# A change to a kernel

A Trainium2 kernel in raw Bass. Each change is traced through the code before it is run; then its result is given, and at the end why.

## The inputs

From the reference program:

~~~python
kernel_name = 'mk_sandwich_d1_jaxref_r4_570d59'
_drawn_inputs = setup_inputs
def setup_inputs(seed: int=0):
    np.random.seed(seed)
    _w = jnp.asarray
    def _L0_attn_setup():
        import jax, jax.numpy as jnp
        import numpy as np
        B, N, DE, H, DH = (2, 256, 256, 16, 64)
        DK = H * DH
        MIN_EXP = -30.0
        EPS = 0.0001
        key = jax.random.key(seed)
        ks = jax.random.split(key, 8)
        def g(i, shape, sc=1.0):
            return jax.random.normal(ks[i], shape, jnp.float32) * sc
        freqs = 10000.0 ** (-np.arange(DH // 2, dtype=np.float64) / (DH // 2))
        omega = jnp.asarray(np.tile(freqs[None, :], (H, 1)), jnp.float32)
        return {'x': g(0, (B, N, DE)), 'Wq': g(1, (DE, 2 * DK), 1.0 / np.sqrt(DE)), 'Wk': g(2, (DE, 2 * DK), 1.0 / np.sqrt(DE)), 'Wv': g(3, (DE, 2 * DK), 1.0 / np.sqrt(DE)), 'Wo': g(4, (2 * DK, DE), 1.0 / np.sqrt(2 * DK)), 'omega': omega, 'mu_raw': g(5, (H,)) - 2.0, 'sigma_raw': g(6, (H,)), 'eta_raw': jnp.ones((H,), jnp.float32), 'gamma_raw': jnp.ones((H,), jnp.float32), 'tau': jnp.ones((H,), jnp.float32), 'nu_raw': jnp.ones((H,), jnp.float32) * 4.0}
    _L0_attn_in = _L0_attn_setup()
    def _L0_ffn_setup():
        import jax, jax.numpy as jnp
        import numpy as np
        DIM = 256
        HIDDEN = 768
        SCALE = 1.0 / 127.0
        def _dequant(w_int, dtype):
            return w_int.astype(dtype) * jnp.asarray(SCALE, dtype)
        key = jax.random.key(seed)
        k_x, k_g, k_u, k_d = jax.random.split(key, 4)
        x = jax.random.normal(k_x, (4, 512, DIM), dtype=jnp.float32)
        w_gate = jax.random.randint(k_g, (HIDDEN, DIM), -127, 128, dtype=jnp.int32)
        w_up = jax.random.randint(k_u, (HIDDEN, DIM), -127, 128, dtype=jnp.int32)
        w_down = jax.random.randint(k_d, (DIM, HIDDEN), -127, 128, dtype=jnp.int32)
        return {'x': x, 'w_gate': w_gate, 'w_up': w_up, 'w_down': w_down}
    _L0_ffn_in = _L0_ffn_setup()
    _d = {'L0_attn_x': _L0_attn_in['x'], 'L0_attn_Wq': _L0_attn_in['Wq'], 'L0_attn_Wk': _L0_attn_in['Wk'], 'L0_attn_Wv': _L0_attn_in['Wv'], 'L0_attn_Wo': _L0_attn_in['Wo'], 'L0_attn_omega': _L0_attn_in['omega'], 'L0_attn_mu_raw': _L0_attn_in['mu_raw'], 'L0_attn_sigma_raw': _L0_attn_in['sigma_raw'], 'L0_attn_eta_raw': _L0_attn_in['eta_raw'], 'L0_attn_gamma_raw': _L0_attn_in['gamma_raw'], 'L0_attn_tau': _L0_attn_in['tau'], 'L0_attn_nu_raw': _L0_attn_in['nu_raw'], 'L0_ffn_w_gate': _L0_ffn_in['w_gate'], 'L0_ffn_w_up': _L0_ffn_in['w_up'], 'L0_ffn_w_down': _L0_ffn_in['w_down']}
    _x0 = _d['L0_attn_x']
    _d['L0_attn_x'] = jax.random.normal(jax.random.fold_in(jax.random.key(seed), 1), (8, 512, 256), dtype=_x0.dtype)
    del _x0
    return _d
def setup_inputs(seed=0):
    import zlib
    import numpy as np
    out = dict(_drawn_inputs(seed))
    spreads = {'L0_attn_eta_raw': (1.0, 0.2),
     'L0_attn_gamma_raw': (1.0, 0.2),
     'L0_attn_tau': (1.0, 0.2),
     'L0_attn_nu_raw': (4.0, 0.2)}
    factors = {}
    for name, (base, spread) in spreads.items():
        noise = np.random.default_rng([zlib.crc32(name.encode()), seed]).standard_normal(out[name].shape)
        drawn = base * np.exp(spread * noise) if base else spread * noise
        out[name] = jnp.asarray(drawn.astype(out[name].dtype))
    for name, factor in factors.items():
        out[name] = (out[name] * factor).astype(out[name].dtype)
    return out
~~~

## The kernel

This version passes the check below. Parts that the changes do not touch are left out, as marked.

~~~python
import math
from collections import namedtuple
from contextlib import ExitStack
import numpy as np
import concourse.bass as bass
from concourse import mybir
F32 = mybir.dt.float32
F32R = mybir.dt.float32r
I32 = mybir.dt.int32
ALU = mybir.AluOpType
ACT = mybir.ActivationFunctionType
It = namedtuple("It", "t half b par slot before behind b_before new opens")
B, N, D = 8, 512, 256
H, DH = 16, 64
DK = H * DH
HID = 768
P = 128
KT = D // P
NT = N // P
HH = 2
G = H // HH
FT = HID // P
W2 = HH * 2 * DH
EPS_LN = 1e-5
EPS_MU = 1e-4
MIN_EXP = -30.0
BIG = 1e18
SCALE = 1.0 / 127.0
MAGIC = 1.5 * 2.0 ** 23
VEC = N + P
E_T, VN_T, T3_T = range(3)
V_EXP, V_LN, V_TABLES = 17, 22, 30
V_ANGLE = [V_TABLES + 10 * k + 7 for k in range(4)]
V_ROPE = [V_TABLES + 10 * k + 10 for k in range(4)]
NCO = 22
TILES = tuple(range(NT - 1, -1, -1))
WS = sum(i + 1 for i in TILES) * P
POOL_SCALES = (0,)
def build(nc, x_d, wq_d, wk_d, wv_d, wo_d, omega_d, raw_d, tau_d, wg_d, wu_d, wd_d, out_d):
    ctx = ExitStack()
    with ctx:
        def sb(name, shape, dt=F32):
            return ctx.enter_context(nc.sbuf_tensor(name, shape, dt))
        def sem(name):
            return ctx.enter_context(nc.semaphore(name))
        def scratch(name, shape):
            return nc.dram_tensor(name, shape, F32, kind="Internal").ap()
# ... lines 48 to 58 left out
        xt = [sb(f"xt{i}", [P, KT, 2, N], F32R) for i in range(2)]
# ... lines 60 to 66 left out
        vt = sb("vt", [P, NT, HH * P])
# ... lines 68 to 94 left out
        def seq(s, k):
            return tabs[s][:, k:k + 2, :].rearrange("p a n -> p (a n)").rearrange("p (j n) -> p j n", j=NT)
# ... lines 97 to 101 left out
        def f_gate(r):
            return tabs[0][:, 6 + r % 2, :]
        def f_hid(r):
            return tabs[0][:, 8 + r % 2, :]
        def hpart(r, a):
            o = (r * 2 + a) * N
            return wt[:, :, :].rearrange("p a n -> p (a n)")[:, o:o + N]
        def bank(name):
            return ctx.enter_context(nc.psum_tensor(name, [P, N], F32))
        pa = [bank("pa0"), bank("pa1")]
        ps = [bank("ps0"), bank("ps1")]
        pp = [bank("pp0"), bank("pp1")]
        py = bank("py")
# ... lines 115 to 142 left out
        v_rdy = sem("v_rdy")
        s_rdy = sem("s_rdy")
        tr_rdy = sem("tr_rdy")
        av_rdy = sem("av_rdy")
# ... lines 147 to 149 left out
        v_act = sem("v_act")
        ln_act = sem("ln_act")
        ex_act = sem("ex_act")
        pt_act = sem("pt_act")
# ... lines 154 to 167 left out
        NPB = len(POOL_SCALES)
# ... lines 169 to 190 left out
        def counts(eng, t, pers):
            if isinstance(t, int):
                return {p: (t + 1) * p for p in pers}
            t = eng.snap(t + 1)
            return {p: eng.snap(t * p) if p > 1 else t for p in pers}
        def credit(eng, *pairs):
            for s, n in pairs:
                if n:
                    eng.sem_inc(s, n)
        def run_iterations(eng, body):
            def snap(v):
                return v if isinstance(v, int) else eng.snap(v)
            body(It(t=0, half=0, b=0, par=0, slot=0, before=None, behind=0, b_before=None, new=0, opens=None))
            def group(gg, par, last):
                t0, h0, g = gg * 2 * B + par * B, gg * B + par * B // 2, gg * 2 + par
                with eng.Fori(0, B // 2 - 1) as i:
                    for k in (1, 2):
                        body(It(t=snap(i * 2 + t0 + k), half=snap(i + h0 + k - 1), b=snap(i * 2 + k), par=par, slot=k % 2,
                                before=par, behind=par, b_before=snap(i * 2 + k - 1), new=None, opens=None))
                body(It(t=snap(t0 + B - 1), half=snap(h0 + B // 2 - 1), b=B - 1, par=par, slot=1, before=par,
                        behind=None if last else 1 - par, b_before=B - 2, new=None,
                        opens=None if last else snap(((g + 1) // 2 + 1) * 64 if isinstance(g, int) else (gg + (1 + par)) * 64)))
                if not last:
                    body(It(t=snap(t0 + B), half=snap(h0 + B // 2), b=0, par=1 - par, slot=0, before=par,
                            behind=1 - par, b_before=B - 1, new=snap(g + 1), opens=None))
# ... lines 216 to 220 left out
        def following(c):
            return {p: v + p for p, v in c.items()}
        def previous(c):
            return {p: v - p for p, v in c.items()}
        def tab(par, hh, k, lo=0, hi=N):
            return tabs[par][:, hh * 3 + k, lo:hi]
        def ropet(par, hh, k):
            return tabs[par][:, 3 * HH + hh * 2 + k, :]
        def wproj(par, m, kt, part, lo, hi):
            o = ((m * KT + kt) * 2 + part) * W2
            return wt[:, par, o + lo:o + hi]
        def width(n):
            return (TILES[n] + 1) * P
        def at(n):
            o = sum(width(k) for k in range(n))
            return slice(o, o + width(n))
        PARTS = ((0, 0), (0, 1), (1, 0))
        def split_views(m, s):
            stage = wt[:, (4 * m + s) % 2, 0:2048]
            raw = tabs[m % 2][:, 0:8, :].rearrange("p a n -> p (a n)")
            if m < 3:
                kt, gh = s // 2, s % 2
                out = stage.rearrange("p (g a h c d) -> p a c g h d", g=4, a=2, h=HH, c=2)
                for c in range(2):
                    o = kt * 2 * DK + c * DK + gh * DK // 2
                    yield out[:, 0, c], out[:, 1, c], raw[:, o:o + DK // 2].rearrange("p (g h d) -> p g h d", g=4, h=HH)
            else:
                out = stage.rearrange("p (h a n) -> p a h n", h=2 * HH, a=2)
                yield out[:, 0], out[:, 1], raw[:, s * 1024:(s + 1) * 1024].rearrange("p (h n) -> p h n", h=2 * HH)
# ... lines 250 to 265 left out
        def _(sp):
# ... lines 267 to 276 left out
            def load_raw(m):
                dst = tabs[m % 2][:, 0:8, :].rearrange("p a n -> p (a n)")
                if m < 3:
                    sp.dma_start(dst.rearrange("p (k n) -> p k n", k=KT), raws[m]).then_inc(raww[m % 2], 16)
                else:
                    for c in range(2):
                        sp.dma_start(dst[c * DH:(c + 1) * DH, :].rearrange("p (h n) -> p h n", h=H),
                                     wo_d[c * DK:(c + 1) * DK, :].rearrange("(h d) n -> d h n", d=DH)
                                     ).then_inc(raww[1], 16)
# ... lines 286 to 328 left out
            def x_load(b, s):
                src = x_d[b].rearrange("(j p) n -> p j n", p=P) if isinstance(b, int) else \
                    x_d[bass.ds(b, 1)].rearrange("b (j p) n -> p (b j) n", p=P)
                sp.dma_start(xraw[s], src).then_inc(x_in[s], 16)
            def x_store(b, s):
                dst = xs_d[b] if isinstance(b, int) else xs_d[bass.ds(b, 1)].rearrange("b p n -> (b p) n")
                sp.dma_start(dst, xt[s][:, :, :, :].rearrange("p k s n -> p (k s n)").bitcast(F32)).then_inc(x_out[s], 16)
            with sp.Fori(0, B // 2 - 1) as i:
                off = [sp.snap(i * 2 + s) for s in range(2)]
# ... lines 338 to 356 left out
            def load_group(g, par):
                one = (lambda d: d[g] if isinstance(g, int) else d[bass.ds(g, 1)])
                def flat(d, pat, pat1):
                    return one(d).rearrange(pat if isinstance(g, int) else pat1)
                sp.dma_start(tabs[par][:, 0:3 * HH, :], flat(tab_d, "p h k n -> p (h k) n", "g p h k n -> (g p) (h k) n")).then_inc(grp[par], 16)
                sp.dma_start(tabs[par][:, 3 * HH:5 * HH, :], flat(rope_d, "p h k n -> p (h k) n", "g p h k n -> (g p) (h k) n")).then_inc(grp[par], 16)
                sp.dma_start(wt[:, par, :].bitcast(F32), flat(ws_d, "p r -> p r", "g p r -> (g p) r")).then_inc(grp[par], 16)
                sp.dma_start(wot[:, par, :].bitcast(F32), flat(wos_d, "p r -> p r", "g p r -> (g p) r")).then_inc(grp[par], 16)
            def load_x(b, s):
                src = xs_d[b] if isinstance(b, int) else xs_d[bass.ds(b, 1)].rearrange("b p n -> (b p) n")
                sp.dma_start(xt[s][:, :, :, :].rearrange("p k s n -> p (k s n)").bitcast(F32), src).then_inc(xt_in[s], 16)
            load_group(0, 0)
            load_x(0, 0)
            load_x(1, 1)
            load_group(1, 1)
            def sequences(t0, last):
                with sp.Fori(0, B // 2 - 1) as i:
                    for s in range(2):
                        nb = sp.snap(i * 2 + s + 2)
                        v = sp.snap((i * 2 + (t0 + (s + 1))) * 2 + 2)
                        sp.wait_ge(v_rdy, v)
                        load_x(nb, s)
                if not last:
                    for s in range(2):
                        v = (t0 + (B - 1 + s)) * 2 + 2
                        sp.wait_ge(v_rdy, v if isinstance(v, int) else sp.snap(v))
                        load_x(s, s)
            def refill(g, par, t0):
                v8, v2, vb = t0 * 8 + 8, t0 * 2 + 2, t0 * (2 * NPB) + 2 * NPB
                if not isinstance(t0, int):
                    v8, v2 = sp.snap(v8), sp.snap(v2)
                    vb = sp.snap(vb) if NPB else 0
                sp.wait_ge(f_dve, v8)
                sp.wait_ge(ek_pool, v8)
                if NPB:
                    sp.wait_ge(b_pool, vb)
                sp.wait_ge(o_rdy, v2)
                load_group(g, par)
# ... lines 395 to 405 left out
            def f_load(b, s):
                src = x_d[b].rearrange("(j p) n -> p j n", p=P) if isinstance(b, int) else \
                    x_d[bass.ds(b, 1)].rearrange("b (j p) n -> p (b j) n", p=P)
                sp.dma_start(f_xin[s], src).then_inc(f_x[s], 16)
            def f_store(b, s):
                dst = out_d[b].rearrange("(j p) n -> p j n", p=P) if isinstance(b, int) else \
                    out_d[bass.ds(b, 1)].rearrange("b (j p) n -> p (b j) n", p=P)
                sp.dma_start(dst, f_outs[s]).then_inc(f_out[s], 16)
# ... lines 414 to 432 left out
        def _(pool):
# ... lines 434 to 444 left out
            def root(chain, v, mark):
                pool.wait_ge(chain, v)
                pool.tensor_tensor(rstd[:, :], rstd[:, :], mhalf[:, :], ALU.pow).then_inc(mark, 1)
# ... lines 448 to 453 left out
            def rope_sin(c, hh, par):
                for m in range(2):
                    pool.wait_ge(pa_act, c[6] + 3 * hh + m + 1)
                    pool.wait_ge(rope, c[4] + 2 * hh + m + 1 - 2)
                    pool.tensor_tensor(swt[:, 2 + m, :], swt[:, m, :], ropet(par, hh, 1), ALU.mult).then_inc(t2_pool, 1)
            def decay_norm(c, hh, n, par):
                i, m = n % 2, 4 * hh + n
                w = width(n)
                if n == 0:
                    pool.wait_ge(pa_act, c[6] + 3 * hh + 3)
                pool.wait_ge(a_dve, c[8] + m + 1 - 2)
                pool.tensor_tensor(ek[:, i, 0:w], tab(par, hh, E_T, N - w), qkb[:, 3 * hh + 2, 0:w],
                                   ALU.mult).then_inc(ek_pool, 1)
            def times_decay(c, hh, n, par):
                m, w = 4 * hh + n, width(n)
                pool.wait_ge(a_dve, c[8] + m + 1)
                pool.tensor_tensor(lg[:, hh, at(n)], lg[:, hh, at(n)], tab(par, hh, E_T, N - w), ALU.mult).then_inc(b_pool, 1)
            def ahead(c, hh, par):
                rope_sin(c, hh, par)
                decay_norm(c, hh, 0, par)
                decay_norm(c, hh, 1, par)
            def unit(c, hh, par):
                for n in POOL_SCALES:
                    times_decay(c, hh, n, par)
                decay_norm(c, hh, 2, par)
                decay_norm(c, hh, 3, par)
            def body(it):
                c = counts(pool, it.t, (8, 6, 4))
                unit(c, 0, it.par)
                ahead(c, 1, it.par)
                unit(c, 1, it.par)
                if it.behind is not None:
                    if it.opens is not None:
                        pool.wait_ge(grp[it.behind], it.opens)
                    ahead(following(c), 0, it.behind)
            pool.wait_ge(grp[0], 64)
# ... lines 490 to 492 left out
            def hidden_low(c, r):
                pool.wait_ge(f_hh, c[FT] + r + 1)
                if r == 0:
                    pool.wait_ge(f_dn, c[2])
                pool.tensor_tensor(hpart(r, 1), f_hid(r), hpart(r, 0).bitcast(F32), ALU.subtract).then_inc(f_hl, 1)
            def f_body(b, nxt):
                c = counts(pool, b, (FT, 8, 4, 2))
                hidden_low(c, 0)
                if nxt:
                    root(f_ln, c[8] + 8 + 3, f_root)
                hidden_low(c, 1)
                if nxt:
                    root(f_ln, c[8] + 8 + 8, f_root)
                for r in range(2, FT):
                    hidden_low(c, r)
                root(f_l3, c[4] + 3, f_rootb)
# ... lines 509 to 514 left out
        def _(pe):
# ... lines 516 to 526 left out
            with pe.Fori(0, B // 2) as i:
                for s in range(2):
# ... lines 529 to 531 left out
                    for kt in range(KT):
# ... lines 533 to 537 left out
                        last.then_inc(x_tr, 1)
            def project(half, c, hh, par, slot, m):
                if hh == 0 and m == 0:
                    v = (half + 1) * 16
                    pe.wait_ge(xt_in[slot], v if isinstance(v, int) else pe.snap(v))
                pe.wait_ge(pa_dve if m else pa_act, c[6] + 3 * hh)
                n = 0
                for kt in range(KT):
                    for a, b in PARTS:
                        last = mm(pa[m][:, :], wproj(par, m, kt, a, hh * P, (hh + 1) * P), xt[slot][:, kt, b, :],
                                  start=(n == 0), stop=(n == 3 * KT - 1))
                        n += 1
                last.then_inc(proj, 1)
            def norm_k(c, hh):
                pe.wait_ge(pa_act, c[6] + 3 * hh + 2)
                pe.wait_ge(pa_dve, c[6] + 3 * hh + 1)
                mm(pa[0][:, :], ones[:, :], sq[:, 1, :], start=True, stop=True).then_inc(proj, 1)
            def norm_q(c, hh):
                pe.wait_ge(pa_dve, c[6] + 3 * hh + 2)
                for i in range(NT):
                    last = mm(pa[1][:, i:i + 1], sq[:, 0, i * P:(i + 1) * P], ones[:, 0:1], start=True, stop=True)
                last.then_inc(proj, 1)
            def values(c, par, slot):
                for half in range(2):
                    if half == 0:
                        pe.wait_ge(pt_act, c[8])
                    for jj in range(2):
                        j = 2 * half + jj
                        n = 0
                        for kt in range(KT):
                            for a, b in PARTS:
                                last = mm(pp[half][:, jj * W2:(jj + 1) * W2], xt[slot][:, kt, a, j * P:(j + 1) * P],
                                          wproj(par, 2, kt, b, 0, W2), start=(n == 0), stop=(n == 3 * KT - 1))
                                n += 1
                    last.then_inc(v_rdy, 1)
            def scores(c, hh, n):
                i, m = n % 2, 4 * hh + n
                w = width(n)
                if n == 0:
                    pe.wait_ge(rope, c[4] + 2 * hh + 2)
                pe.wait_ge(a_dve, c[8] + m + 1 - 2)
                mm(ps[i][:, 0:w], qkb[:, 3 * hh, TILES[n] * P:(TILES[n] + 1) * P], qkb[:, 3 * hh + 1, 0:w],
                   start=True, stop=True).then_inc(s_rdy, 1)
            def turn(c, hh, n):
                i, m = n % 2, 4 * hh + n
                pe.wait_ge(ex_act, c[8] + m + 1)
                if hh == 0 and n < 2:
                    pe.wait_ge(v_act, c[2] + n + 1)
                else:
                    pe.wait_ge(pt_act, c[8] + m + 1 - 2)
                for j in range(TILES[n] + 1):
                    o = at(n).start + j * P
                    last = pe.transpose(pp[i][:, j * P:(j + 1) * P], pr[:, hh, o:o + P], ident[:, :])
                last.then_inc(tr_rdy, 1)
            def attend(c, hh, n):
                i, m = n % 2, 4 * hh + n
                I = TILES[n]
                pe.wait_ge(pt_act, c[8] + m + 1)
                if n == 0:
                    pe.wait_ge(v_act, c[2] + 2)
                    if hh == 0:
                        pe.wait_ge(acc_dve, c[2] + 2 - 2)
                    pe.wait_ge(y_dve, c[2] + hh + 1 - 1)
                for j in range(I + 1):
                    last = mm(py[:, I * P:(I + 1) * P], pt[:, i, j * P:(j + 1) * P], vt[:, j, hh * P:(hh + 1) * P],
                              start=(j == 0), stop=(j == I))
                last.then_inc(av_rdy, 1)
            def turn_y(c, hh):
                pe.wait_ge(y_dve, c[2] + hh + 1)
                if hh == 0:
                    pe.wait_ge(acc_dve, c[2] + 1 - 2)
                else:
                    pe.wait_ge(yl_dve, c[2] + 1)
                for j in range(NT):
                    last = pe.transpose(po[:, j * P:(j + 1) * P], ysb[:, j, :], ident[:, :])
                last.then_inc(yt_rdy, 1)
            def out_project(c, par):
                pe.wait_ge(yl_dve, c[2] + 2)
                for half, dst in enumerate((po, py)):
                    for jj in range(2):
                        j = 2 * half + jj
                        n = 0
                        for hh in range(HH):
                            for a, b in PARTS:
                                last = mm(dst[:, jj * D:(jj + 1) * D], yhl[:, hh, a, j * P:(j + 1) * P],
                                          wot[:, par, (hh * 2 + b) * D:(hh * 2 + b + 1) * D],
                                          start=(n == 0), stop=(n == 3 * HH - 1))
                                n += 1
                    last.then_inc(o_rdy, 1)
            PERS = (8, 6, 4, 2)
            def body(it):
                c = counts(pe, it.t, PERS)
                cp, cn = previous(c), following(c)
                old = it.before is not None
                scores(c, 0, 0)
                scores(c, 0, 1)
                if old:
                    turn(cp, 0, 0)
                    turn(cp, 0, 1)
                project(it.half, c, 1, it.par, it.slot, 0)
                scores(c, 0, 2)
                if old:
                    attend(cp, 0, 0)
                    turn(cp, 0, 2)
                    attend(cp, 0, 1)
                scores(c, 0, 3)
                project(it.half, c, 1, it.par, it.slot, 1)
                if old:
                    turn(cp, 0, 3)
                    attend(cp, 0, 2)
                    turn(cp, 1, 0)
                    attend(cp, 0, 3)
                    turn(cp, 1, 1)
                norm_k(c, 1)
                norm_q(c, 1)
                if old:
                    attend(cp, 1, 0)
                    turn(cp, 1, 2)
                    turn_y(cp, 0)
                    attend(cp, 1, 1)
                    turn(cp, 1, 3)
                    attend(cp, 1, 2)
                    attend(cp, 1, 3)
                scores(c, 1, 0)
                scores(c, 1, 1)
                if it.opens is not None:
                    pe.wait_ge(grp[it.behind], it.opens)
                nxt = it.behind is not None
                half = it.half + it.slot
                if nxt:
                    project(half, cn, 0, it.behind, 1 - it.slot, 0)
                if old:
                    turn_y(cp, 1)
                scores(c, 1, 2)
                if nxt:
                    project(half, cn, 0, it.behind, 1 - it.slot, 1)
                scores(c, 1, 3)
                values(c, it.par, it.slot)
                if nxt:
                    norm_k(cn, 0)
                    norm_q(cn, 0)
                if old:
                    out_project(cp, it.before)
            pe.wait_ge(grp[0], 64)
            c0 = counts(pe, 0, PERS)
            project(0, c0, 0, 0, 0, 0)
            project(0, c0, 0, 0, 0, 1)
            norm_k(c0, 0)
            norm_q(c0, 0)
            run_iterations(pe, body)
            c = counts(pe, G * B - 1, PERS)
            for hh in range(HH):
                for n in range(NT):
                    turn(c, hh, n)
                    attend(c, hh, n)
                turn_y(c, hh)
            out_project(c, 1)
            credit(pe, (f_tr, 2), (f_g, FT), (f_u, FT), (f_dn, 2))
            def f_transposes(c, s):
                pe.wait_ge(f_norm, c[1] + 2)
                for kt in range(KT):
                    pe.wait_ge(f_hi, c[2] + kt + 1 - 2)
                    pe.wait_ge(f_lo, c[2] + kt + 1 - 2)
                    for j in range(NT):
                        last = pe.transpose(pp[kt][:, j * P:(j + 1) * P], f_nrm[:, j, kt * P:(kt + 1) * P], ident[:, :])
                    last.then_inc(f_tr, 1)
# ... lines 704 to 717 left out
            def down(c):
                for half, dst in enumerate((py, po)):
# ... lines 720 to 730 left out
                    last.then_inc(f_dn, 1)
            def f_body(b, s, nxt):
                c = counts(pe, b, (FT, 2, 1))
                for r in range(FT):
                    gate_up(c, s, r)
                if nxt:
                    f_transposes({p: v + p for p, v in c.items()}, 1 - s)
                down(c)
# ... lines 739 to 745 left out
        def _(act):
            credit(act, (pa_act, 6), (v_act, 2), (ln_act, 8), (ex_act, 8), (pt_act, 8), (yh_act, 2), (x_hi, 2))
            n_act = [0]
            def a_step(ins):
                n_act[0] += 1
                ins.then_inc(p_act, 1)
                act.wait_ge(p_act, n_act[0])
# ... lines 753 to 776 left out
            for n in range(9):
                act.wait_ge(ffn_tr, n + 1)
                act.activation(jobs[4 * n][1], ps[n % 2][:, :], ACT.Copy).then_inc(ffn_ev, 1)
            with act.Fori(0, B // 2) as i:
                c16 = act.snap(i * 16 + 16)
                for s in range(2):
                    c = act.snap(i * 4 + 2 * s + 2)
                    for kt in range(KT):
                        act.wait_ge(x_tr, c + kt + 1)
                        if kt == 0:
                            act.wait_ge(x_out[s], c16)
                        act.activation(xt[s][:, kt, 0, :], pp[kt][:, :], ACT.Copy).then_inc(x_hi, 1)
            def swap(c, hh, m):
                act.wait_ge(proj, c[8] + 4 * hh + 1 + m)
                act.wait_ge(t2_pool, c[4] + 2 * hh + m + 1 - 2)
                act.activation(sq[:, m, :], pa[m][:, :], ACT.Square)
                scale = -2.0 if m == 0 else 1.0
                act.activation(swt[0:DH, m, :], pa[m][DH:P, :], ACT.Copy, scale=scale)
                act.activation(swt[DH:P, m, :], pa[m][0:DH, :], ACT.Copy, scale=scale).then_inc(pa_act, 1)
            def keep_norm_k(c, hh):
                act.wait_ge(proj, c[8] + 4 * hh + 3)
                act.wait_ge(ek_pool, c[8] + 4 * hh + 4 - 8)
                act.activation(qkb[:, 3 * hh + 2, :], pa[0][:, :], ACT.Copy).then_inc(pa_act, 1)
            def keep_values(c):
                for half in range(2):
                    act.wait_ge(v_rdy, c[2] + 1 + half)
                    if half == 0:
                        act.wait_ge(av_rdy, c[8])
                    act.activation(vt[:, 2 * half:2 * half + 2, :].rearrange("p a n -> p (a n)"), pp[half][:, :],
                                   ACT.Copy).then_inc(v_act, 1)
            def log(c, hh, n):
                m = 4 * hh + n
                act.wait_ge(cd_dve, c[8] + m + 1)
                act.activation(lg[:, hh, at(n)], lg[:, hh, at(n)], ACT.Ln,
                               bias=qn[:, hh, 0, TILES[n]:TILES[n] + 1]).then_inc(ln_act, 1)
            def exp(c, hh, n):
                m, q = 4 * hh + n, NT * hh + TILES[n]
                act.wait_ge(f_dve, c[8] + m + 1)
                act.wait_ge(tr_rdy, c[8] + m + 1 - 8)
                act.activation(pr[:, hh, at(n)], lg[:, hh, at(n)], ACT.Exp, bias=nmax[:, q:q + 1], scale=-1.0,
                               accum_out=den[:, q:q + 1]).then_inc(ex_act, 1)
            def keep_turned(c, hh, n):
                i, m = n % 2, 4 * hh + n
                w = width(n)
                act.wait_ge(tr_rdy, c[8] + m + 1)
                act.wait_ge(av_rdy, c[8] + m + 1 - 2)
                act.activation(pt[:, i, 0:w], pp[i][:, 0:w], ACT.Copy).then_inc(pt_act, 1)
            def y_high(c, hh):
                act.wait_ge(yt_rdy, c[2] + hh + 1)
                if hh == 0:
                    act.wait_ge(o_rdy, c[2] + 2 - 2)
                act.activation(yhl[:, hh, 0, :], po[:, :], ACT.Copy).then_inc(yh_act, 1)
            PERS = (8, 6, 4, 2)
            def body(it):
                c = counts(act, it.t, PERS)
                cp, cn = previous(c), following(c)
                old = it.before is not None
                if old:
                    exp(cp, 1, 0)
                    keep_turned(cp, 0, 0)
                    exp(cp, 1, 1)
                    keep_turned(cp, 0, 1)
                    exp(cp, 1, 2)
                    exp(cp, 1, 3)
                swap(c, 1, 0)
                if old:
                    keep_turned(cp, 0, 2)
                log(c, 0, 0)
                log(c, 0, 1)
                if old:
                    keep_turned(cp, 0, 3)
                swap(c, 1, 1)
                if old:
                    keep_turned(cp, 1, 0)
                log(c, 0, 2)
                log(c, 0, 3)
                if old:
                    keep_turned(cp, 1, 1)
                keep_norm_k(c, 1)
                if old:
                    y_high(cp, 0)
                    keep_turned(cp, 1, 2)
                    keep_turned(cp, 1, 3)
                nxt = it.behind is not None
                log(c, 1, 0)
                if nxt:
                    swap(cn, 0, 0)
                log(c, 1, 1)
                if old:
                    y_high(cp, 1)
                if nxt:
                    swap(cn, 0, 1)
                log(c, 1, 2)
                log(c, 1, 3)
                keep_values(c)
                if nxt:
                    keep_norm_k(cn, 0)
                for n in range(NT):
                    exp(c, 0, n)
            c0 = counts(act, 0, PERS)
            swap(c0, 0, 0)
            swap(c0, 0, 1)
            keep_norm_k(c0, 0)
            run_iterations(act, body)
            c = counts(act, G * B - 1, PERS)
            for n in range(NT):
                exp(c, 1, n)
            for hh in range(HH):
                for n in range(NT):
                    keep_turned(c, hh, n)
                y_high(c, hh)
            credit(act, (f_hi, 2), (f_silu, FT), (f_hh, FT), (f_ev, 2))
            def f_high(c, s):
                for kt in range(KT):
                    act.wait_ge(f_tr, c[2] + kt + 1)
                    if kt == 0:
                        act.wait_ge(f_u, c[FT])
                    act.activation(xt[s][:, kt, 0, :], pp[kt][:, :], ACT.Copy).then_inc(f_hi, 1)
            def silu(c, r):
                act.wait_ge(f_g, c[FT] + r + 1)
                act.wait_ge(f_h, c[FT] + r + 1 - 2)
                act.activation(f_gate(r), pa[r % 2][:, :], ACT.Silu, scale=SCALE).then_inc(f_silu, 1)
            def hidden_high(c, r):
                act.wait_ge(f_h, c[FT] + r + 1)
                if r == 0:
                    act.wait_ge(f_dn, c[2] + 2 - 2)
                act.activation(hpart(r, 0), f_hid(r), ACT.Copy).then_inc(f_hh, 1)
            def f_body(b, s, nxt):
                c = counts(act, b, (FT, 2, 1))
                silu(c, 0)
# ... lines 907 to 912 left out
                for half, src in enumerate((py, po)):
                    act.wait_ge(f_dn, c[2] + half + 1)
                    act.wait_ge(f_res, c[1] + 1)
                    act.activation(f_y[:, 2 * half:2 * half + 2, :], src[:, :].rearrange("p (j n) -> p j n", j=2),
                                   ACT.Copy, scale=SCALE).then_inc(f_ev, 1)
            act.preload_act_table(ACT.Silu)
            f_high(counts(act, 0, (FT, 2)), 0)
# ... lines 920 to 925 left out
        def _(dve):
# ... lines 927 to 930 left out
            def step(ins):
                done[0] += 1
                ins.then_inc(p_dve, 1)
                dve.wait_ge(p_dve, done[0])
            def settle(v):
                if not isinstance(v, int):
                    dve.sem_inc(settled, 1)
            def col(k, n=1):
                return hp[:, k:k + n]
# ... lines 940 to 977 left out
            TWO_PI = (6.28125, 1.9350051879882812e-3, 3.0199159819567529e-7)
# ... lines 979 to 1014 left out
            with dve.Fori(0, B // 2) as i:
                i16 = dve.snap(i * 16 + 16)
                for s in range(2):
# ... lines 1018 to 1023 left out
                    for kt in range(KT):
                        dve.wait_ge(x_hi, c2 + kt + 1)
                        tt(xt[s][:, kt, 1, :], pp[kt][:, :], xt[s][:, kt, 0, :].bitcast(F32), ALU.subtract).then_inc(x_lo, 1)
            def rotate(c, hh, par, m):
                dve.wait_ge(pa_act, c[6] + 3 * hh + 1 + m)
                dst = qkb[:, 3 * hh + m, :]
                if m == 0:
                    stt(dst, pa[0][:, :], -2.0, ropet(par, hh, 0), ALU.mult, ALU.mult).then_inc(pa_dve, 1)
                else:
                    tt(dst, pa[1][:, :], ropet(par, hh, 0), ALU.mult).then_inc(pa_dve, 1)
            def rotated(c, hh, m):
                dst = qkb[:, 3 * hh + m, :]
                dve.wait_ge(pa_dve, c[6] + 3 * hh + m + 1)
                dve.wait_ge(t2_pool, c[4] + 2 * hh + m + 1)
                tt(dst, dst, swt[:, 2 + m, :], ALU.add).then_inc(rope, 1)
            def keep_norm_q(c, hh):
                dve.wait_ge(proj, c[8] + 4 * hh + 4)
                dve.tensor_copy(qn[:, hh, 0, :], pa[1][:, 0:NT])
                ts(qn[:, hh, 1, :], pa[1][:, 0:NT], -1.0, None, ALU.mult).then_inc(pa_dve, 1)
            def distance_a(c, hh, n):
                i, m, w = n % 2, 4 * hh + n, width(n)
                dve.wait_ge(s_rdy, c[8] + m + 1)
                dve.wait_ge(ek_pool, c[8] + m + 1)
                dve.wait_ge(ex_act, c[8] + m + 1 - 8)
                tt(lg[:, hh, at(n)], ps[i][:, 0:w], ek[:, i, 0:w], ALU.add).then_inc(a_dve, 1)
            def distance_b(c, hh, n, par):
                if n in POOL_SCALES:
                    return
                m, w = 4 * hh + n, width(n)
                dve.wait_ge(a_dve, c[8] + m + 1)
                tt(lg[:, hh, at(n)], lg[:, hh, at(n)], tab(par, hh, E_T, N - w), ALU.mult).then_inc(b_dve, 1)
            def distance_c(c, hh, n, par):
                w = width(n)
                before = sum(1 for q in POOL_SCALES if q <= n)
                if n in POOL_SCALES:
                    dve.wait_ge(b_pool, c[2] * NPB + NPB * hh + before)
                else:
                    dve.wait_ge(b_dve, c[2] * (4 - NPB) + (4 - NPB) * hh + n + 1 - before)
                stt(lg[:, hh, at(n)], lg[:, hh, at(n)], qn[:, hh, 1, TILES[n]:TILES[n] + 1], tab(par, hh, VN_T, N - w),
                    ALU.max, ALU.add).then_inc(cd_dve, 1)
            def logits(c, hh, n, par):
                m, w, q = 4 * hh + n, width(n), NT * hh + TILES[n]
                dve.wait_ge(ln_act, c[8] + m + 1)
                settle(c[8])
                dve.tensor_tensor_reduce(lg[:, hh, at(n)], lg[:, hh, at(n)], tab(par, hh, T3_T, N - w), ncog[:, par, hh:hh + 1],
                                         3e38, ALU.add, ALU.min, nmax[:, q:q + 1]).then_inc(f_dve, 1)
            def keep_y(c, hh):
                dve.wait_ge(ex_act, c[8] + 4 * hh + 4)
                rec(rden[:, NT * hh:NT * hh + NT], den[:, NT * hh:NT * hh + NT]).then_inc(rd_dve, 1)
                dve.wait_ge(rd_dve, c[2] + hh + 1)
                dve.wait_ge(av_rdy, c[8] + 4 * hh + 4)
                dve.wait_ge(yt_rdy, c[2] + hh + 1 - 1)
                tt(ysb[:, :, :], py[:, :].rearrange("p (j n) -> p j n", j=NT),
                   rden[:, NT * hh:NT * hh + NT].unsqueeze(2).broadcast_to([P, NT, P]), ALU.mult).then_inc(y_dve, 1)
            def y_low(c, hh):
                dve.wait_ge(yh_act, c[2] + hh + 1)
                tt(yhl[:, hh, 1, :], po[:, :], yhl[:, hh, 0, :].bitcast(F32), ALU.subtract).then_inc(yl_dve, 1)
            def add_output(c, b):
                for half, src in enumerate((po, py)):
                    dve.wait_ge(o_rdy, c[2] + half + 1)
                    if isinstance(b, int):
                        dst = accf[:, b * NT * D + half * N:b * NT * D + half * N + N]
                    else:
                        dst = accf[:, bass.ds(b * (NT * D) + half * N, N)]
                    tt(dst, dst, src[:, :], ALU.add).then_inc(acc_dve, 1)
            PERS = (8, 6, 4, 2)
            def body(it):
                c = counts(dve, it.t, PERS)
                cp, cn = previous(c), following(c)
                old = it.before is not None
                if it.new is not None:
                    start(it.new, it.par)
                for hh in range(HH):
                    nxt = (c, 1, it.par) if hh == 0 else (cn, 0, it.behind)
                    if hh and it.opens is not None:
                        dve.wait_ge(grp[it.behind], it.opens)
                    more = nxt[2] is not None
                    distance_a(c, hh, 0)
                    distance_a(c, hh, 1)
                    distance_b(c, hh, 0, it.par)
                    distance_b(c, hh, 1, it.par)
                    distance_c(c, hh, 0, it.par)
                    distance_c(c, hh, 1, it.par)
                    if more:
                        rotate(*nxt, 0)
                    distance_a(c, hh, 2)
                    distance_a(c, hh, 3)
                    distance_b(c, hh, 2, it.par)
                    distance_b(c, hh, 3, it.par)
                    distance_c(c, hh, 2, it.par)
                    distance_c(c, hh, 3, it.par)
                    if more:
                        rotate(*nxt, 1)
                        rotated(nxt[0], nxt[1], 0)
                    logits(c, hh, 0, it.par)
                    logits(c, hh, 1, it.par)
                    if old and hh == 0:
                        keep_y(cp, 0)
                    if old and hh:
                        y_low(cp, 1)
                    if more:
                        rotated(nxt[0], nxt[1], 1)
                    logits(c, hh, 2, it.par)
                    logits(c, hh, 3, it.par)
                    if more:
                        keep_norm_q(nxt[0], nxt[1])
                    if old and hh == 0:
                        y_low(cp, 0)
                        keep_y(cp, 1)
                    if old and hh:
                        add_output(cp, it.b_before)
            def start(g, par):
                if isinstance(g, int):
                    src, v = nco[:, g * HH:(g + 1) * HH], g + 1
                else:
                    src, v = nco[:, bass.ds(g * HH, HH)], dve.snap(g + 1)
                dve.tensor_copy(ncog[:, par, :], src).then_inc(ncog_dve, 1)
                dve.wait_ge(ncog_dve, v)
                settle(v)
            dve.wait_ge(nco_in, 16)
            dve.wait_ge(consts, 7)
            dve.wait_ge(grp[0], 64)
            c0 = counts(dve, 0, PERS)
            rotate(c0, 0, 0, 0)
            rotated(c0, 0, 0)
            rotate(c0, 0, 0, 1)
# ... lines 1150 to 1158 left out
            def acc_of(b, j0=0, n=NT):
                if isinstance(b, int):
                    return accf[:, (b * NT + j0) * D:(b * NT + j0 + n) * D]
                return accf[:, bass.ds(b * (NT * D) + j0 * D, n * D)]
            def front(b, c, s, xv):
                def part0():
                    dve.wait_ge(f_x[s], xv)
                    settle(c[2])
                    norm(lambda j: acc_of(b, j, 1), lambda j: f_tmp[:, j, :], f_ln, c[8], 0, f_root, c[2] + 1, f_ln)
                def part1():
                    dve.wait_ge(f_ln, c[8] + 4)
                    tt(acc_of(b), f_tmp.rearrange("p j n -> p (j n)"), f_xin[s].rearrange("p j n -> p (j n)"),
                       ALU.add).then_inc(f_ln, 1)
                    dve.wait_ge(f_ln, c[8] + 5)
                def part2():
                    dve.wait_ge(f_tr, c[2])
                    settle(xv)
                    norm(lambda j: acc_of(b, j, 1), lambda j: f_nrm[:, j, :], f_ln, c[8], 5, f_root, c[2] + 2, f_norm)
                return [part0, part1, part2]
            def split_low(c, s):
                for kt in range(KT):
                    dve.wait_ge(f_hi, c[2] + kt + 1)
                    tt(xt[s][:, kt, 1, :], pp[kt][:, :], xt[s][:, kt, 0, :].bitcast(F32), ALU.subtract).then_inc(f_lo, 1)
            def hidden(c, r):
                dve.wait_ge(f_silu, c[FT] + r + 1)
                dve.wait_ge(f_u, c[FT] + r + 1)
                dve.wait_ge(f_hl, c[FT] + r + 1 - 2)
                dve.wait_ge(f_hh, c[FT] + r + 1 - 2)
                stt(f_hid(r), ps[r % 2][:, :], SCALE, f_gate(r), ALU.mult, ALU.mult).then_inc(f_h, 1)
            def back(b, c, s, ov):
                dve.wait_ge(f_ev, c[2] + 2)
                norm(lambda j: f_y[:, j, :], lambda j: f_tmp[:, j, :], f_l3, c[4], 0, f_rootb, c[1] + 1, f_l3)
                dve.wait_ge(f_l3, c[4] + 4)
                dve.wait_ge(f_out[s], ov)
                tt(f_outs[s].rearrange("p j n -> p (j n)"), f_tmp.rearrange("p j n -> p (j n)"), acc_of(b),
                   ALU.add).then_inc(f_res, 1)
            FP = (FT, 8, 4, 2, 1)
            def f_body(b, s, i, nxt):
                c = counts(dve, b, FP)
                parts = [None] * 3
# ... lines 1199 to 1220 left out
_INS = ['L0_attn_x', 'L0_attn_Wq', 'L0_attn_Wk', 'L0_attn_Wv', 'L0_attn_Wo', 'L0_attn_omega', 'L0_attn_mu_raw',
        'L0_attn_sigma_raw', 'L0_attn_eta_raw', 'L0_attn_gamma_raw', 'L0_attn_nu_raw', 'L0_attn_tau',
        'L0_ffn_w_gate', 'L0_ffn_w_up', 'L0_ffn_w_down']
def kernel(**inputs):
# ... lines 1225 to 1228 left out
    for name in _INS:
        a = np.ascontiguousarray(inputs[name])
        arrays[f"in_{name}"] = a
        args.append(nc.dram_tensor(f"in_{name}", a.shape, mybir.dt.from_np(a.dtype), kind="ExternalInput").ap())
    out = nc.dram_tensor("out", (B, N, D), F32, kind="ExternalOutput").ap()
# ... lines 1234 to 1237 left out
~~~

## The check

Each version is built for the chip and then run in the instruction-level simulator with its race detector on. The run must end, and the outputs must be finite and agree with the reference within bounds. A version can fail by a data race, a semaphore race, a deadlock, NaN or inf, wrong values, a read of memory that it has not written, or a refusal by the build. The simulator fills memory that was never written with NaN and refuses most reads of bytes that still belong to an earlier tile. The race detector takes semaphore waits and drains, with what follows from them, as order. Queue order serves between TensorE's matmuls and transposes, except in the row-tile case below; on another engine it does not order a compute instruction's write after an earlier compute instruction's read, whatever the distance. It also counts as data races, when nothing orders them, two engines on one PSUM bank and 32-partition quadrant, reads included; two matmuls from different row tiles of one tiling mode into one bank and quadrant; and two Pool instructions in which different Q7 cores both read or both write the same 16 partitions, the cores being counted from each operand's start partition. A wait on an engine's compute instruction covers its earlier compute instructions. Most reads of SBUF or PSUM bytes last written under another tensor's name are refused, padding included.

## Change 1, to the kernel above

~~~diff
--- before.py
+++ after.py
@@ -557,19 +557,18 @@
                 for i in range(NT):
                     last = mm(pa[1][:, i:i + 1], sq[:, 0, i * P:(i + 1) * P], ones[:, 0:1], start=True, stop=True)
                 last.then_inc(proj, 1)
-            def values(c, par, slot):
-                for half in range(2):
-                    if half == 0:
-                        pe.wait_ge(pt_act, c[8])
-                    for jj in range(2):
-                        j = 2 * half + jj
-                        n = 0
-                        for kt in range(KT):
-                            for a, b in PARTS:
-                                last = mm(pp[half][:, jj * W2:(jj + 1) * W2], xt[slot][:, kt, a, j * P:(j + 1) * P],
-                                          wproj(par, 2, kt, b, 0, W2), start=(n == 0), stop=(n == 3 * KT - 1))
-                                n += 1
-                    last.then_inc(v_rdy, 1)
+            def values(c, par, slot, half):
+                if half == 0:
+                    pe.wait_ge(pt_act, c[8])
+                for jj in range(2):
+                    j = 2 * half + jj
+                    n = 0
+                    for kt in range(KT):
+                        for a, b in PARTS:
+                            last = mm(pp[half][:, jj * W2:(jj + 1) * W2], xt[slot][:, kt, a, j * P:(j + 1) * P],
+                                      wproj(par, 2, kt, b, 0, W2), start=(n == 0), stop=(n == 3 * KT - 1))
+                            n += 1
+                last.then_inc(v_rdy, 1)
             def scores(c, hh, n):
                 i, m = n % 2, 4 * hh + n
                 w = width(n)
@@ -629,6 +628,8 @@
                 c = counts(pe, it.t, PERS)
                 cp, cn = previous(c), following(c)
                 old = it.before is not None
+                nxt = it.behind is not None
+                half = it.half + it.slot
                 scores(c, 0, 0)
                 scores(c, 0, 1)
                 if old:
@@ -636,46 +637,45 @@
                     turn(cp, 0, 1)
                 project(it.half, c, 1, it.par, it.slot, 0)
                 scores(c, 0, 2)
+                scores(c, 0, 3)
+                project(it.half, c, 1, it.par, it.slot, 1)
                 if old:
                     attend(cp, 0, 0)
                     turn(cp, 0, 2)
                     attend(cp, 0, 1)
-                scores(c, 0, 3)
-                project(it.half, c, 1, it.par, it.slot, 1)
-                if old:
                     turn(cp, 0, 3)
                     attend(cp, 0, 2)
-                    turn(cp, 1, 0)
                     attend(cp, 0, 3)
-                    turn(cp, 1, 1)
                 norm_k(c, 1)
                 norm_q(c, 1)
                 if old:
+                    turn(cp, 1, 0)
+                    turn(cp, 1, 1)
+                    turn_y(cp, 0)
+                scores(c, 1, 0)
+                scores(c, 1, 1)
+                if old:
                     attend(cp, 1, 0)
                     turn(cp, 1, 2)
-                    turn_y(cp, 0)
                     attend(cp, 1, 1)
                     turn(cp, 1, 3)
                     attend(cp, 1, 2)
                     attend(cp, 1, 3)
-                scores(c, 1, 0)
-                scores(c, 1, 1)
                 if it.opens is not None:
                     pe.wait_ge(grp[it.behind], it.opens)
-                nxt = it.behind is not None
-                half = it.half + it.slot
                 if nxt:
                     project(half, cn, 0, it.behind, 1 - it.slot, 0)
-                if old:
-                    turn_y(cp, 1)
                 scores(c, 1, 2)
                 if nxt:
                     project(half, cn, 0, it.behind, 1 - it.slot, 1)
                 scores(c, 1, 3)
-                values(c, it.par, it.slot)
+                if old:
+                    turn_y(cp, 1)
+                values(c, it.par, it.slot, 0)
                 if nxt:
                     norm_k(cn, 0)
                     norm_q(cn, 0)
+                values(c, it.par, it.slot, 1)
                 if old:
                     out_project(cp, it.before)
             pe.wait_ge(grp[0], 64)
@@ -797,13 +797,12 @@
                 act.wait_ge(proj, c[8] + 4 * hh + 3)
                 act.wait_ge(ek_pool, c[8] + 4 * hh + 4 - 8)
                 act.activation(qkb[:, 3 * hh + 2, :], pa[0][:, :], ACT.Copy).then_inc(pa_act, 1)
-            def keep_values(c):
-                for half in range(2):
-                    act.wait_ge(v_rdy, c[2] + 1 + half)
-                    if half == 0:
-                        act.wait_ge(av_rdy, c[8])
-                    act.activation(vt[:, 2 * half:2 * half + 2, :].rearrange("p a n -> p (a n)"), pp[half][:, :],
-                                   ACT.Copy).then_inc(v_act, 1)
+            def keep_values(c, half):
+                act.wait_ge(v_rdy, c[2] + 1 + half)
+                if half == 0:
+                    act.wait_ge(av_rdy, c[8])
+                act.activation(vt[:, 2 * half:2 * half + 2, :].rearrange("p a n -> p (a n)"), pp[half][:, :],
+                               ACT.Copy).then_inc(v_act, 1)
             def log(c, hh, n):
                 m = 4 * hh + n
                 act.wait_ge(cd_dve, c[8] + m + 1)
@@ -830,49 +829,51 @@
             def body(it):
                 c = counts(act, it.t, PERS)
                 cp, cn = previous(c), following(c)
-                old = it.before is not None
+                old, nxt = it.before is not None, it.behind is not None
                 if old:
                     exp(cp, 1, 0)
                     keep_turned(cp, 0, 0)
                     exp(cp, 1, 1)
                     keep_turned(cp, 0, 1)
+                swap(c, 1, 0)
+                if old:
                     exp(cp, 1, 2)
                     exp(cp, 1, 3)
-                swap(c, 1, 0)
+                swap(c, 1, 1)
                 if old:
                     keep_turned(cp, 0, 2)
                 log(c, 0, 0)
                 log(c, 0, 1)
                 if old:
                     keep_turned(cp, 0, 3)
-                swap(c, 1, 1)
+                log(c, 0, 2)
+                log(c, 0, 3)
+                keep_norm_k(c, 1)
                 if old:
                     keep_turned(cp, 1, 0)
-                log(c, 0, 2)
-                log(c, 0, 3)
-                if old:
                     keep_turned(cp, 1, 1)
-                keep_norm_k(c, 1)
-                if old:
                     y_high(cp, 0)
                     keep_turned(cp, 1, 2)
+                log(c, 1, 0)
+                if old:
                     keep_turned(cp, 1, 3)
-                nxt = it.behind is not None
-                log(c, 1, 0)
+                log(c, 1, 1)
                 if nxt:
                     swap(cn, 0, 0)
-                log(c, 1, 1)
                 if old:
                     y_high(cp, 1)
                 if nxt:
                     swap(cn, 0, 1)
                 log(c, 1, 2)
                 log(c, 1, 3)
-                keep_values(c)
+                keep_values(c, 0)
+                exp(c, 0, 0)
+                exp(c, 0, 1)
                 if nxt:
                     keep_norm_k(cn, 0)
-                for n in range(NT):
-                    exp(c, 0, n)
+                exp(c, 0, 2)
+                exp(c, 0, 3)
+                keep_values(c, 1)
             c0 = counts(act, 0, PERS)
             swap(c0, 0, 0)
             swap(c0, 0, 1)
@@ -1104,23 +1105,22 @@
                     distance_b(c, hh, 1, it.par)
                     distance_c(c, hh, 0, it.par)
                     distance_c(c, hh, 1, it.par)
-                    if more:
-                        rotate(*nxt, 0)
                     distance_a(c, hh, 2)
                     distance_a(c, hh, 3)
                     distance_b(c, hh, 2, it.par)
                     distance_b(c, hh, 3, it.par)
                     distance_c(c, hh, 2, it.par)
                     distance_c(c, hh, 3, it.par)
+                    if old and hh:
+                        keep_y(cp, 1)
                     if more:
+                        rotate(*nxt, 0)
                         rotate(*nxt, 1)
                         rotated(nxt[0], nxt[1], 0)
+                    if old:
+                        (y_low if hh else keep_y)(cp, hh)
                     logits(c, hh, 0, it.par)
                     logits(c, hh, 1, it.par)
-                    if old and hh == 0:
-                        keep_y(cp, 0)
-                    if old and hh:
-                        y_low(cp, 1)
                     if more:
                         rotated(nxt[0], nxt[1], 1)
                     logits(c, hh, 2, it.par)
@@ -1129,7 +1129,6 @@
                         keep_norm_q(nxt[0], nxt[1])
                     if old and hh == 0:
                         y_low(cp, 0)
-                        keep_y(cp, 1)
                     if old and hh:
                         add_output(cp, it.b_before)
             def start(g, par):
~~~

### Trace

1. Diff in order.
   - `values` takes `half`: same matmuls into `pp[half]`, same `pt_act` wait at half 0, `v_rdy` per call.
   - PE body: `nxt` and `half` are set at the top. `scores(c,0,3)` and `project(c,1,..,1)` precede `attend(cp,0,0)`. `turn(cp,1,0/1)` and `turn_y(cp,0)` follow `norm_q(c,1)`. `scores(c,1,0/1)` precede `attend(cp,1,0)`. `turn_y(cp,1)` follows `scores(c,1,3)`. `values` 1 follows `norm_q(cn,0)`.
   - ACT: `keep_values` takes `half`.
   - ACT body: the swaps, `keep_norm_k(c,1)`, `log(c,1,0)`, `keep_turned` and `exp(c,0,*)` move, and `keep_values(c,1)` ends the body.
   - DVE body: both rotates follow `distance_c(..,3)`. `keep_y(cp,0)` and `y_low(cp,1)` precede `logits(..,0)`. `keep_y(cp,1)` moves to hh=1, before the rotates.
   - DVE hunk 2 removes the old `keep_y(cp,1)`.

2. Counts. With t=5, `c[8]`=48, `cp[8]`=40, `c[6]`=36, `c[2]`=12, `cp[2]`=10. ACT's credits (`pt_act` 8, `v_act` 2) make `c[p]` the total at the start of iteration t. Each semaphore must keep its increment order. `proj`: project 0, project 1, norm_k, norm_q per head, kept. `tr_rdy`, `av_rdy`, `pt_act`: m=0..7, kept. `ex_act`: cp head 1, then c head 0, kept. `pa_act`: swap, swap, norm, kept. `pa_dve`: rotate 0, rotate 1, norm_q, kept. `y_dve`, `yl_dve`: 0 then 1, kept. No printed threshold changes its meaning, and each of these has one incrementing engine.

3. Does splitting `values` lose the guard on `pp[1]`? Half 0 waits `pt_act >= c[8]` = 48, which is `keep_turned(cp,1,3)`, the last reader of either bank. Half 1 is later on PE, and only projections and norms into `pa` lie between. The next `turn(cp,0,0)` waits `v_act >= cp[2]+1`, and `turn(cp,0,1)` waits `cp[2]+2`. Both banks stay covered. `load_x` waits the second `v_rdy` of t before overwriting `xt[slot]`; it comes after `project(cn,..)`, which reads the other slot. That project needs only the load released by iteration t-1, so there is no cycle.

4. Does `keep_values(c,1)` overwrite `vt[:,2:4]` while attended? Its own half has no `av_rdy` wait, but half 0 on the same queue waited `av_rdy >= c[8]`, the last attend of cp. Attends for c wait `v_act >= c[2]+2`. Covered.

5. PE first half, t=5. `project(c,1,..,1)` waits `pa_dve >= 39`, which is `keep_norm_q(c,0)` from the previous DVE body. `scores(c,0,3)` waits `a_dve >= 50`, from `distance_a(c,0,1)`. `swap(c,1,1)` on ACT follows `exp(cp,1,3)`, which needs the last `logits` of t-1. `keep_turned(cp,0,2)` needs `turn(cp,0,2)` and `attend(cp,0,0)`, which depend only on `keep_turned(cp,0,0)`. `attend(cp,0,3)` needs `keep_turned(cp,0,3)`, behind `log(c,0,1)`, hence `distance_c(c,0,1)`; its Pool scale waits only `a_dve >= 49`. All are met.

6. Does the DVE delay of `rotate(c,1,0)` block PE? `norm_k(c,1)` waits `pa_dve >= 40`. DVE reaches the rotate after `distance_a(c,0,3)`, whose scores are already ahead on PE and whose `ek` comes from Pool `decay_norm(c,0,3)` (`a_dve >= 50`). `rotate(c,1,1)` needs swap 1, ahead on ACT. `rotated(c,1,0)` needs Pool `rope_sin`, which waits only for the swap and earlier rope. `norm_q` then proceeds.

7. `turn_y(cp,0)` now sits before `scores(c,1,0)`: can `y_dve >= 11` arrive? `keep_y(cp,0)` waits `av_rdy >= 44`, the head-0 attends already ahead on PE, and `yt_rdy >= 10` from the previous iteration. Met. `scores(c,1,0)` waits `rope >= 28` (`c[4]`=24): `rotated(c,1,1)` follows two logits, whose logs precede on ACT. ACT's `y_high(cp,0)` stands after `keep_turned(cp,1,1)`; `turn(cp,1,1)` is ahead of `turn_y` on PE. Met.

8. The tightest loop: `attend(cp,1,3)` waits `pt_act >= 48`. `keep_turned(cp,1,3)` now stands behind `log(c,1,0)`, which waits `cd_dve >= 53`. `distance_c(c,1,0)` follows `distance_a(c,1,0/1)`, needing scores (1,0) and (1,1), now before these attends. DVE first does `y_low(cp,0)`, needing `y_high(cp,0)`, which precedes on ACT. Pool's `ek` needs `keep_norm_k(c,1)`, also earlier. `distance_a(c,1,2)` comes after this `distance_c`. The loop is open.

9. `keep_y(cp,1)` before `rotate(cn,0,0)`. It waits `av_rdy >= 48`, `ex_act >= 48` and `yt_rdy >= 11`. DVE reaches it after `distance_a(c,1,3)`, whose scores need `project(cn,0,..,1)` ahead: `pa_dve >= 42`, from `keep_norm_q(c,1)` in hh=0. `turn_y(cp,1)` then needs `y_dve >= 12` and `yl_dve >= 11`, both available. ACT's `y_high(cp,1)` precedes `swap(cn,0,1)`; the swap feeds `rotate(cn,0,1)`, after `keep_y` on DVE. `y_low(cp,1)` needs only that `y_high`. No cycle.

10. Tail. `keep_values(c,0)` needs values 0, which has no dependence on logits. `exp(c,0,0)` needs `logits(c,0,0)`, long issued. `keep_norm_k(cn,0)` needs `norm_k(cn,0)`: swap 1 and rotate 0, both met. Values 1 follows `norm_q(cn,0)`, waiting rotate 1. `out_project(cp)` waits `yl_dve >= 12`. Pool's `rope_sin(cn,0)` needs swaps and `unit(c,1)`; the latter needs `a_dve >= 54`, already met.

11. Memory hazards of moved accesses. `den[:,0:4]`: `exp(c,0,0)` waits `f_dve >= 49`, and `keep_y(cp,0)` is now before that logits. `den[:,4:8]`: `exp(c,1,0)` waits `f_dve >= 53`, after `keep_y(cp,1)`. `ysb` is guarded by `yt_rdy`. `py`: `attend(cp,1,0)` waits `y_dve >= 11`, and `out_project` follows `keep_y(cp,1)` through `yl_dve`. `po`: `turn_y(cp,1)` waits `yl_dve >= 11`, and `y_low` waits `yh_act`, so ACT and DVE never share the bank. `pa[0]`: rotate waits the swap, `norm_k` waits both. `qkb` head 0, rewritten by `rotate(cn,0,*)`: DVE has waited `s_rdy` for `scores(c,0,3)`. `qn`: the reads before `keep_norm_q` are ordered through `cd_dve`, `log`, `ln_act`. `ps[0]` for `scores(c,1,0)` waits `a_dve >= 51`.

12. Ends. At t=0 `old` is false: no cp call is issued, and `values` meets the credited 8. At the last t `nxt` is false, and DVE issues `keep_y(cp,1)` and `y_low(cp,1)` under `old` alone. The PE and ACT epilogues find `v_act` complete. Group opening: PE waits `grp` before `project(cn)`, and DVE waits at the start of hh=1, before the rotates. Part of `run_iterations` and the DVE epilogue are left out; their contents are not assumed.

13. Python names: the ternary gives `keep_y(cp,0)` and `y_low(cp,1)`. Both `values` and both `keep_values` calls match the new signatures. PE's `half` is defined before use. No new operand or buffer arises.

14. Forecast: no fault was found. The riskiest move is `keep_turned(cp,1,3)` behind `log(c,1,0)`. It is closed by the moved `scores(c,1,1)` ahead of `attend(cp,1,0)`. The reordering should run through with unchanged arithmetic.

Verdict before the run: it passes the check (chance of passing: 90 in 100).

### Result

The version passed the check.

## Why change 1 passed

A near version deadlocked:

~~~text
DeadlockException: Deadlock detected!
simulate(): machine quiescent with 6 timeline(s) still parked — deadlock:
  Core 0: PE waits for DVE, DVE waits for PE.
  The program has branches, so an instruction said to be still to come may never run.
  Core 0: PE is stuck at I-2274 (EventSemaphore, just before kernel.py:611): y_dve (Sem153) is 3 and must be >= 4. DVE I-9798 (TensorTensor, kernel.py:1077) adds 1 on each pass of its loop, and DVE is stuck in that loop at I-9859; 31 more instructions would add to it.
[cut]
~~~

From that version to this one:

~~~diff
--- before.py
+++ after.py
@@ -669,7 +669,7 @@
                 if nxt:
                     project(half, cn, 0, it.behind, 1 - it.slot, 1)
+                scores(c, 1, 3)
                 if old:
                     turn_y(cp, 1)
-                scores(c, 1, 3)
                 values(c, it.par, it.slot, 0)
                 if nxt:
~~~

The riskiest order is `scores(c, 1, 3)` before `turn_y(cp, 1)` on PE. The change puts `keep_y(cp, 1)` on DVE after `distance_a(c, hh, 3)` of hh = 1. That call waits for the `s_rdy` increment of `scores(c, 1, 3)`, while `turn_y(cp, 1)` waits `y_dve >= cp[2] + 2`, which `keep_y(cp, 1)` supplies. With the scores first, DVE can finish `distance_a` and `keep_y`, and PE can then go on.

The near version swaps only these two PE calls. PE then waits for `y_dve` before issuing the scores that DVE needs. The message fits: `y_dve` is 3 and must be at least 4. At t = 1, `cp[2]` is 2, so the threshold is 4; the value 3 is what `keep_y(cp, 0)` leaves. The message names the PE wait and says that DVE waits for PE. The DVE wait on `s_rdy` is likely, since that part is cut.

In the kernel before the change, `turn_y(cp, 1)` stood before `scores(c, 1, 2)` safely, because `keep_y(cp, 1)` ran at the end of hh = 0, before any hh = 1 `distance_a`.

The deciding rule is that each engine runs its own instruction stream in order, and a wait blocks everything behind it. The message confirms that PE and DVE wait for each other.

The trace in hindsight. Step 9 decided it, with step 1's "`turn_y(cp,1)` follows `scores(c,1,3)`"; step 9 did not itself state that order, and step 14 ranked another loop as riskiest.

Step 2, "make `c[p]` the total at the start of iteration t": that holds for `v_act` (12 at t = 5) but not for `pt_act`, which is 40, that is `cp[8]`, there and reaches `c[8]` = 48 only with `keep_turned(cp, 1, 3)` inside iteration t.

Step 3, "only projections and norms": between the two `values` calls stand only `norm_k(cn, 0)` and `norm_q(cn, 0)`.

Step 5, "depend only on `keep_turned(cp,0,0)`": at t = 5 they also wait `ex_act >= 43`, `v_act >= 12`, `acc_dve >= 10` and `y_dve >= 10`. "its Pool scale": n = 1 is scaled on DVE; the Pool wait of 49 belongs to n = 0.

Step 10, "no dependence on logits": `pt_act >= 48` rests on the previous iteration's logits through `exp(cp, 1, 3)`, and on this iteration's head-0 logits, because `keep_turned(cp, 1, 3)` stands behind `log(c, 1, 0)`, whose `distance_c(c, 1, 0)` follows them on DVE.

The pass settles the step 12 doubt about left-out epilogue lines for the simulator; a chip is not run.

To carry over. When a consumer such as `keep_y` moves later on one in-order queue, list the waits it now stands behind, and check that the other engine issues their producers before its own wait on that consumer.
